# Spectral graph layers from a computed eigendecomposition, followed by an LSTM

A Trainium2 kernel in raw Bass, and a series of changes to it. Each change is traced through the code, then its result is given.

The kernel reduces a 256 by 256 matrix `A` to tridiagonal form in 256 Householder steps, grouped into `PHASES` that shrink the columns and row tiles in use, while `QT` collects the reflections. Eigenvalues are then searched by counting negative pivots over several rounds, eigenvectors go into `Z` and `ZT`, and `U` and `UT` are formed from them. Later loops over `PAIRS` take two batch chunks at a time through the graph layers and the LSTM gates. Each engine runs its own instruction stream: the tensor engine multiplies into eight PSUM banks, the scalar engine copies and activates, the vector engine does the step arithmetic. All order between them comes from explicit semaphore counts, and `Chain` keeps such a count for successive instructions of one engine.

## The inputs

The reference program's inputs, by name, type and shape:

~~~text
x: float32 [32, 256, 128]
adj: float32 [256, 256]
L0_gnn_W1: float32 [128, 128]
L0_gnn_b1: float32 [128]
L0_gnn_W2: float32 [128, 128]
L0_gnn_b2: float32 [128]
L1_gnn_Wg0: float32 [128, 128]
L1_gnn_bg0: float32 [128]
L1_gnn_Wg1: float32 [128, 128]
L1_gnn_bg1: float32 [128]
L1_gnn_Wih: float32 [4, 512, 128]
L1_gnn_Whh: float32 [4, 512, 128]
L1_gnn_bih: float32 [4, 512]
L1_gnn_bhh: float32 [4, 512]
~~~

## The kernel

This version passes the check below. Parts that the changes do not touch are left out, as marked.

~~~python
from contextlib import ExitStack
import concourse.bass as bass
from concourse import mybir
ALU = mybir.AluOpType
ACT = mybir.ActivationFunctionType
F32 = mybir.dt.float32
AX_X = mybir.AxisListType.X
P = 128
T = 2
N = T * P
LN_EPS = 1e-5
TINY = 1e-30
POINTS = 7
ROUNDS = 6
BIG = 1e38
FLOOR = 1e-37
DEFLATE = 8.0 * 2.0 ** -24
class Chain:
    def __init__(self, engine, sem, base=0):
        self.engine, self.sem, self.base, self.n = engine, sem, base, 0
    def post(self, ins):
        self.n += 1
        ins.then_inc(self.sem, 1)
    def wait(self, n):
        self.engine.wait_ge(self.sem, self.base + n)
    def __call__(self, ins):
        self.n += 1
        ins.then_inc(self.sem, 1)
        self.engine.wait_ge(self.sem, self.base + self.n)
def spectral_lstm_kernel(nc, x, adj, W1, b1, W2, b2, Wg0, bg0, Wg1, bg1, Wih, Whh, bih, bhh, out, DEBUG=None):
    B = x.shape[0]
    with ExitStack() as ctx:
        def sb(name, shape, dt=F32):
            return ctx.enter_context(nc.sbuf_tensor(name, shape, dt))
        def sem(name):
            return ctx.enter_context(nc.semaphore(name))
        banks = [ctx.enter_context(nc.psum_tensor(f"bank{i}", [P, 512], F32)) for i in range(8)]
        GR = 4
        H = P // 2
# ... lines 40 to 44 left out
        A = sb("A", [P, T, N + 1])
        I_vec = sb("I_vec", [P, T, N + 1])
        I_ = I_vec[:, :, 0:N]
# ... lines 48 to 52 left out
        QT = sb("QT", [P, T, N])
# ... lines 54 to 56 left out
        U = sb("U", [P, T, N])
        UT = sb("UT", [P, T, N])
        S = sb("S", [P, T, N])
        rowA = sb("rowA", [P, N])
        rowB = sb("rowB", [P, N])
        rowC = sb("rowC", [P, N])
        rowD = sb("rowD", [P, N])
        deg_col = sb("deg_col", [P, T])
        dinv_col = sb("dinv_col", [P, T])
        sr = sb("sr", [P, 2])
        sigma, root = sr[:, 0:1], sr[:, 1:2]
        signed_sr = sb("signed_sr", [P, 2])
        sgh = sb("sgh", [P, 1])
        minus_flag = sb("minus_flag", [P, 1])
        sm = sb("sm", [P, 8])
        NB = sb("NB", [P, N])
        junk = sb("junk", [P, T, N])
        Aa = sb("Aa", [P, T])
        below_next = sb("below_next", [P, T])
        VP = [sb(f"VP{i}", [P, 4, T]) for i in range(2)]
        parts_of = [sb(f"parts{i}", [P, 4, T]) for i in range(2)]
        base_col = sb("base_col", [P, T])
        col_A, col_I, col_below = (sb(n, [P, T]) for n in ("col_A", "col_I", "col_below"))
# ... lines 80 to 86 left out
        F = GR * POINTS
        GRID = H * F
# ... lines 89 to 114 left out
        Z = sb("Z", [P, T, N])
        ZT = sb("ZT", [P, T, N])
# ... lines 117 to 126 left out
        D = P
        C = B // 8
        CHUNKS = B // C
        CW = C * D
        xs = sb("xs", [P, T, B * D])
        G = sb("G", [P, T, B * D])
# ... lines 133 to 139 left out
        WT = [sb("WihT", [P, 16, P]), sb("WhhT", [P, 16, P])]
# ... lines 141 to 151 left out
        MV = sb("MV", [P, T, B, 2])
# ... lines 153 to 155 left out
        def tiles(flat):
            return flat.rearrange("p (t n) -> p t n", t=T)
        def sequences(flat):
            return flat.rearrange("p (c n) -> p c n", c=C)
# ... lines 160 to 176 left out
        JOBS = []
# ... lines 178 to 185 left out
        NJ = len(JOBS)
        GATES = [3 if s_ == 0 else 4 for _, s_, _, _, _ in JOBS]
        NG = sum(GATES)
        PAIRS = CHUNKS // 2
        def jobs_before(i, k, s):
            return i * 2 * NJ + 2 * k + s
        def acts_before(i, k, s):
            return i * 2 * NG + 2 * sum(GATES[:k]) + s * GATES[k]
        def prods_before(i, k, s):
            later = [2 if step else 0 for _, step, _, _, _ in JOBS]
            return i * 2 * sum(later) + 2 * sum(later[:k]) + s * later[k]
        def shaped(flat, shape):
            n = 1
            for k in shape:
                n *= k
            return flat[:, 0:n] if len(shape) == 1 else flat[:, 0:n].rearrange("p (c w) -> p c w", c=shape[0])
# ... lines 202 to 260 left out
        ZT_ready = sem("ZT_ready")
        ZT_saved = sem("ZT_saved")
        Uraw_ready = sem("Uraw_ready")
        Uraw_saved = sem("Uraw_saved")
        gram_ready = sem("gram_ready")
        gram_saved = sem("gram_saved")
        U_ready = sem("U_ready")
        U_saved = sem("U_saved")
        stored = sem("stored")
        PHASES = [(k * 32, (k + 1) * 32, k * 32) for k in range(8)]
        HH = (24, 21)
        def hh_before(j, t0):
            return j * HH[0] if t0 == 0 else j * HH[1] + P * (HH[0] - HH[1])
        def qtmp_before(j, t0):
            return j * 2 if t0 == 0 else j + P
        MS_FIRST = 2 * (P - 1) + 10
        MS_LINKS = MS_FIRST + 3
        QC = P // 4
        def pivots_done(i):
            return 2 + 2 * i
        CONSTS = 8 + POINTS
        block = ctx.enter_context(nc.Block())
        @block.sync
        def _(sp):
            sp.dma_start(adj_sb[:], adj.rearrange("(t p) n -> p t n", p=P)).then_inc(loaded_adj, 16)
            for dst, src in ((W1s, W1), (W2s, W2), (Wg0s, Wg0), (Wg1s, Wg1)):
                sp.dma_start(dst[:], src).then_inc(w_loaded, 16)
            sp.dma_start(b1_bc[:], b1.partition_broadcast(P)).then_inc(w_loaded, 16)
            sp.dma_start(b2_bc[:], b2.partition_broadcast(P)).then_inc(w_loaded, 16)
            for k in range(C):
                sp.dma_start(bg0_row[:, k, :], bg0.unsqueeze(0)).then_inc(w_loaded, 16)
            sp.dma_start(bg1_row[:], bg1.unsqueeze(0)).then_inc(w_loaded, 16)
            for w_, (src, bsrc) in enumerate(((Wih, bih), (Whh, bhh))):
                sp.dma_start(wstage[w_].rearrange("p (k d) -> p k d", k=16),
# ... lines 295 to 299 left out
            if not DEBUG:
                with sp.Fori(0, CHUNKS) as c:
                    sp.wait_ge(out_ready, (c + 1) * T * C)
                    for t in range(T):
                        sp.dma_start(out[bass.ds(c * C, C), t * P:(t + 1) * P, :].rearrange("b p d -> p b d"),
                                     xs[:, t, bass.ds(c * CW, CW)].rearrange("p (b d) -> p b d", b=C)
                                     ).then_inc(stored, 16)
                sp.wait_ge(stored, 16 * T * CHUNKS)
            if DEBUG:
                sp.wait_ge(U_saved, 2)
# ... lines 310 to 315 left out
                sp.dma_start(o[:, 1, 1024:1280], e_row[:]).then_inc(stored, 16)
                sp.dma_start(o[:, 0, 1280:1282], lo[:]).then_inc(stored, 16)
                sp.wait_ge(stored, 16 * 7)
        @block.gpsimd
        def _(pool):
# ... lines 321 to 328 left out
            nc.gpsimd.memset(VP[1][:], 0.0).then_inc(v_kept, 1)
            nc.gpsimd.memset(parts_of[1][:], 0.0).then_inc(nrv_ready, 1)
            link(nc.gpsimd.memset(ident[:], 0.0))
            nc.gpsimd.affine_select(out=ident[:], in_=ident[:], compare_op=ALU.not_equal, fill=1.0, base=0,
# ... lines 333 to 382 left out
        def _(act):
            act.wait_ge(consts, CONSTS)
            for k in range(8):
                act.wait_ge(wT_ready, k + 1)
                nc.scalar.activation(WT[k // 4][:, k % 4 * 4:k % 4 * 4 + 4, :].rearrange("p k d -> p (k d)"),
                                     banks[4 + k % 4][:, :], ACT.Copy).then_inc(wT_saved, 1)
            act.wait_ge(rsum_ready, 2)
            nc.scalar.activation(bias[:], banks[3][:, 256:272], ACT.Copy).then_inc(rsum_saved, 1)
            for k in range(2):
                nc.scalar.activation(rsum_row[:, k, :], banks[3][0:1, 0:N], ACT.Copy).then_inc(rsum_saved, 1)
            act.wait_ge(deg_ready, 1)
            nc.scalar.activation(rowC[:], rowB[:], ACT.Sqrt).then_inc(degroot_ready, 1)
            for j0, j1, c0 in PHASES:
                t0 = c0 // P
                with act.Fori(j0 // 2, j1 // 2) as half_j:
                    for odd in range(2):
                        n = act.snap(half_j * 2 + (odd + 1))
                        j = half_j * 2 + odd
                        act.wait_ge(sigma_ready, n)
                        nc.scalar.activation(root, sigma, ACT.Sqrt).then_inc(root_ready, 1)
                        act.wait_ge(A_done, n)
                        for src, dst in ((A, col_A), (I_vec, col_I), (below, col_below)):
                            nc.scalar.activation(dst[:, t0:T], src[:, t0:T, bass.ds(j + 1, 1)].squeeze(2),
                                                 ACT.Copy).then_inc(cols_ready, 1)
                        act.wait_ge(nrv_ready, n)
                        act.wait_ge(qrow_ready, act.snap(half_j * 2 + (odd + 2)))
                        act.wait_ge(QT_done, qtmp_before(j, t0) + 1)
                        for t in range(t0, T):
# ... lines 411 to 413 left out
            with act.Fori(0, CHUNKS) as c:
                for t in range(T):
                    nc.scalar.activation(xst[:, t, :], xs[:, t, bass.ds(c * CW, CW)], ACT.Copy).then_inc(xst_ready, 1)
                for t in range(T):
                    act.wait_ge(xT_ready, c * T + t + 1)
                    nc.scalar.activation(xT[:, t, :], banks[1 + t][:, :], ACT.Copy).then_inc(xT_saved, 1)
                for t in range(T):
                    act.wait_ge(G_ready, c * T + t + 1)
                    nc.scalar.activation(G[:, t, bass.ds(c * CW, CW)], banks[3 + t][:, :],
                                         ACT.Copy).then_inc(G_saved, 1)
            act.wait_ge(Znorm_ready, 1)
            nc.scalar.activation(zr[:, 0:2], nsq[:], ACT.Sqrt).then_inc(Zroot_ready, 1)
            with act.Fori(0, PAIRS) as i:
                for s in range(2):
                    for t in range(T):
                        act.wait_ge(aggb_ready, 1 + (i * 2 + s) * T + t + 1)
                        nc.scalar.activation(rls[s][:, t, :], rls[s][:, t, :], ACT.Relu).then_inc(relu_ready, 1)
                for s in range(2):
                    for t in range(T):
                        act.wait_ge(ur_ready, (i * 2 + s) * T + t + 1)
                        nc.scalar.activation(urTs[s][:, 2 * t:2 * t + 2, :].rearrange("p c n -> p (c n)"),
                                             banks[4 * s + 2 + t][:, :], ACT.Copy).then_inc(ur_saved, 1)
            act.wait_ge(x1_stats, 1)
            nc.scalar.activation(rsq[:], MV[:, :, :, 1], ACT.Sqrt, bias=eps_col[:, 0:1]).then_inc(x1_root, 1)
            with act.Fori(0, PAIRS) as i:
                for s in range(2):
                    if s == 0:
                        act.wait_ge(x1c_ready, (i + 1) * 2 * T * C)
                    for t in range(T):
                        nc.scalar.activation(x1c[s][:, t, :], xs[:, t, bass.ds(i * (2 * CW) + s * CW, CW)],
                                             ACT.Copy).then_inc(x1s_ready, 1)
                for s in range(2):
                    for t in range(T):
                        act.wait_ge(ax_ready, (i * 2 + s) * T + t + 1)
                        nc.scalar.activation(axT[s][:, 2 * t:2 * t + 2, :].rearrange("p c n -> p (c n)"),
                                             banks[4 * s + 2 + t][:, :], ACT.Copy).then_inc(ax_saved, 1)
                for s in range(2):
                    for t in range(T):
                        act.wait_ge(h1_ready, (i * 2 + s) * T + t + 1)
                        nc.scalar.activation(h1[s][:, t, :], banks[4 * s + t][:, :], ACT.Relu).then_inc(h1_saved, 1)
                for s in range(2):
                    for t in range(T):
                        act.wait_ge(ah_ready, (i * 2 + s) * T + t + 1)
                        nc.scalar.activation(ahT[s][:, 2 * t:2 * t + 2, :].rearrange("p c n -> p (c n)"),
                                             banks[4 * s + 2 + t][:, :], ACT.Copy).then_inc(ah_saved, 1)
                for s in range(2):
                    for t in range(T):
                        act.wait_ge(h2_ready, (i * 2 + s) * T + t + 1)
                        nc.scalar.activation(hc[s][:, 2 * t:2 * t + 2, :].rearrange("p c n -> p (c n)"),
                                             banks[4 * s + t][:, :], ACT.Relu).then_inc(h2_saved, 1)
                for k, (wd, step, _, _, shape) in enumerate(JOBS):
                    for s in range(2):
# ... lines 466 to 481 left out
        def _(pe):
# ... lines 483 to 504 left out
            def over_rows(out_ap, lhs, rhs, t0):
                for t in range(t0, T):
                    ins = nc.tensor.matmul(out_ap, lhs(t), rhs(t), start=(t == t0), stop=(t == T - 1))
                return ins
# ... lines 509 to 514 left out
            ins.then_inc(rsum_ready, 1)
            nc.tensor.transpose(banks[3][:, 256:272], bstage[:, 0, :], ident[0:16, 0:16]).then_inc(rsum_ready, 1)
            pe.wait_ge(rsum_saved, 3)
            for j0, j1, c0 in PHASES:
                t0, w = c0 // P, N - c0
                with pe.Fori(j0 // 2, j1 // 2) as half_j:
                    for odd in range(2):
                        n = pe.snap(half_j * 2 + (odd + 1))
                        j = half_j * 2 + odd
                        pe.wait_ge(a_ready, n)
                        over_rows(banks[odd][:, 0:w + 1], lambda t: I_vec[:, t, N:N + 1].to_broadcast([P, P]),
                                  lambda t: I_vec[:, t, c0:N + 1], t0).then_inc(arow_ready, 1)
                        pe.wait_ge(v_kept, n)
                        pe.wait_ge(QT_done, qtmp_before(j, t0) + 1)
                        over_rows(banks[5][:, 0:N], lambda t: VP[1 - odd][:, 0, t:t + 1].to_broadcast([P, P]),
                                  lambda t: QT[:, t, :], t0).then_inc(qrow_ready, 1)
                        pe.wait_ge(p_ready, n)
                        over_rows(banks[2][:, 0:w + 1], lambda t: VP[odd][:, 1, t:t + 1].to_broadcast([P, P]),
                                  lambda t: I_vec[:, t, c0:N + 1], t0).then_inc(prow_ready, 1)
            pe.wait_ge(diag_ready, 1)
            for t in range(T):
                ins = nc.tensor.matmul(banks[0][:, 0:N], ones[:], msk[:, t, :], start=(t == 0), stop=(t == T - 1))
            ins.then_inc(drow_ready, 1)
            pe.wait_ge(QT_done, qtmp_before(N, 1) + 1)
            pe.wait_ge(w_loaded, 16 * (7 + C))
            with pe.Fori(0, CHUNKS) as c:
# ... lines 541 to 546 left out
                for t in range(T):
# ... lines 548 to 553 left out
                    ins.then_inc(G_ready, 1)
            pe.wait_ge(G_saved, 1 + CHUNKS * T)
            def search_products(n):
                pe.wait_ge(last_ready, n)
                nc.tensor.matmul(banks[6][:, 0:F], swap[:], last[:], start=True, stop=True).then_inc(partner_ready, 1)
                pe.wait_ge(count_ready, n)
                nc.tensor.matmul(banks[7][:, 0:F], pair[:], cnt[:], start=True, stop=True).then_inc(total_ready, 1)
            search_products(1)
            pe.wait_ge(spread_ready, 1)
            for k in range(4):
                nc.tensor.matmul(banks[k][:, 0:GRID // 4], ones[:],
                                 spread_cnt[:, k * (H // 4):(k + 1) * (H // 4), :].rearrange("p h f -> p (h f)"),
                                 start=True, stop=True).then_inc(allcnt_ready, 1)
            with pe.Fori(0, ROUNDS - 1) as r:
                search_products(pe.snap(r + 2))
            pe.wait_ge(q_ready, 1)
            for k in range(2):
                nc.tensor.matmul(banks[6 + k][:, :], swap[:], q4[:, k * 512:(k + 1) * 512], start=True,
                                 stop=True).then_inc(qswap_ready, 1)
            pe.wait_ge(amax_ready, 2)
            nc.tensor.matmul(banks[0][:, 0:2], ones[:], pv[:, 0:2], start=True, stop=True).then_inc(alam_ready, 1)
            pe.wait_ge(Z_ready, T)
            for t in range(T):
# ... lines 577 to 580 left out
            def square(bank, lhsT, rhs):
                for m in range(T):
                    for k in range(T):
                        ins = nc.tensor.matmul(banks[bank][:, m * N:(m + 1) * N], lhsT[:, k, m * P:(m + 1) * P],
                                               rhs[:, k, :], start=(k == 0), stop=(k == T - 1))
                return ins
            square(2, QT, ZT).then_inc(Uraw_ready, 1)
            square(3, ZT, QT).then_inc(Uraw_ready, 1)
            pe.wait_ge(Uraw_saved, 2)
            square(4, U, U).then_inc(gram_ready, 1)
            pe.wait_ge(gram_saved, 1)
            square(5, UT, Xp).then_inc(U_ready, 1)
            square(6, Xp, UT).then_inc(U_ready, 1)
            pe.wait_ge(U_saved, 2)
            with pe.Fori(0, PAIRS) as i:
                pe.wait_ge(aggb_ready, 1 + i * (2 * T))
                for s in range(2):
                    for m in range(T):
                        for k in range(T):
                            ins = nc.tensor.matmul(banks[4 * s + m][:, :], U[:, k, m * P:(m + 1) * P],
                                                   G[:, k, bass.ds(i * (2 * CW) + s * CW, CW)], start=(k == 0),
                                                   stop=(k == T - 1))
                        ins.then_inc(agg_ready, 1)
                pe.wait_ge(y_used, 1 + i * (2 * T))
                for s in range(2):
                    pe.wait_ge(relu_ready, (i * 2 + s + 1) * T)
                    for b in range(C):
                        o = banks[4 * s + 2 + b // 2][:, b % 2 * N:(b % 2 + 1) * N]
                        for k in range(T):
                            ins = nc.tensor.matmul(o, rls[s][:, k, b * P:(b + 1) * P], UT[:, k, :], start=(k == 0),
                                                   stop=(k == T - 1))
                        if b % 2:
                            ins.then_inc(ur_ready, 1)
                for s in range(2):
                    pe.wait_ge(ur_saved, (i * 2 + s + 1) * T)
                    for t in range(T):
                        for b in range(C):
                            ins = nc.tensor.matmul(banks[4 * s + 2 + t][:, b * P:(b + 1) * P],
                                                   urTs[s][:, b, t * P:(t + 1) * P], W2s[:], start=True, stop=True)
                        ins.then_inc(y_ready, 1)
            def gate_products(k, s, which, rhs, start, stop):
                wd, step, _, _, shape = JOBS[k]
                for g_ in (0, 2, 1, 3):
                    if g_ == 1 and step == 0:
                        continue
                    ins = nc.tensor.matmul(shaped(banks[4 * s + g_][:, :], shape),
                                           WT[which][:, 4 * (wd - 1) + g_, :], rhs, start=start, stop=stop)
                return ins
            def times_adj(src, s, done):
                for b in range(C):
                    o = banks[4 * s + 2 + b // 2][:, b % 2 * N:(b % 2 + 1) * N]
                    for k in range(T):
                        ins = nc.tensor.matmul(o, src[:, k, b * P:(b + 1) * P], adjT[:, k, :], start=(k == 0),
                                               stop=(k == T - 1))
                    if b % 2:
                        ins.then_inc(done, 1)
            with pe.Fori(0, PAIRS) as i:
# ... lines 638 to 655 left out
                for s in range(2):
                    pe.wait_ge(ah_saved, (i * 2 + s + 1) * T)
                    for t in range(T):
                        nc.tensor.matmul(banks[4 * s + t][:, :], bg1_row[:], rsum_row[:].rearrange("o c n -> o (c n)"),
                                         start=True, stop=False)
                        nc.tensor.matmul(banks[4 * s + t][:, :], Wg1s[:],
                                         ahT[s][:, 2 * t:2 * t + 2, :].rearrange("p c n -> p (c n)"),
                                         start=False, stop=True).then_inc(h2_ready, 1)
                for k, (wd, step, seq, _, shape) in enumerate(JOBS):
                    for s in range(2):
# ... lines 666 to 684 left out
        def _(dve):
            V = nc.vector
# ... lines 687 to 701 left out
            link(V.scalar_tensor_tensor(out=rowA[:], in0=banks[2][:, 0:N], scalar=2.0, in1=rowD[:],
                                        op0=ALU.mult, op1=ALU.subtract))
            V.tensor_scalar(rowB[:], rowA[:], TINY, None, ALU.max).then_inc(deg_ready, 1)
            dve.wait_ge(degroot_ready, 1)
            link(V.reciprocal(rowD[:], rowC[:]))
# ... lines 707 to 725 left out
            for j0, j1, c0 in PHASES:
                t0, w = c0 // P, N - c0
                ts = slice(t0, T)
                with dve.Fori(j0 // 2, j1 // 2) as half_j:
                    for odd in range(2):
# ... lines 731 to 739 left out
                        dve.wait_ge(arow_ready, n)
                        V.tensor_scalar(sigma, arow[:, w:w + 1], TINY, None, ALU.max).then_inc(sigma_ready, 1)
                        hh.post(V.tensor_scalar(a_lead, arow[:, lead], 1.0, None, ALU.mult))
                        def times_column(t):
                            hh.post(V.tensor_tensor_reduce(out=junk[:, t, 0:w], in0=A[:, t, c0:N], in1=arow[:, 0:w],
                                                           scale=1.0, scalar=0.0, op0=ALU.mult, op1=ALU.add,
                                                           accum_out=Aa[:, t:t + 1]))
                        times_column(t0)
                        hh.wait(1)
                        hh.post(V.tensor_scalar(sgh[:], a_lead, 0.0, -0.5, ALU.is_ge, ALU.add))
                        at_sgh = hh.n
                        dve.wait_ge(root_ready, n)
                        hh.post(V.reciprocal(sm[:, 0:1], root))
                        hh.wait(at_sgh)
                        hh.post(V.tensor_tensor(signed_sr[:], sr[:], sgh[:].to_broadcast([P, 2]), ALU.mult))
                        at_signed = hh.n
                        if t0 == 0:
                            times_column(1)
                        hh.wait(at_signed)
                        hh.post(V.scalar_tensor_tensor(out=nb, in0=sm[:, 0:1], scalar=signed_sr[:, 0:1],
                                                       in1=signed_sr[:, 1:2], op0=ALU.mult, op1=ALU.add))
                        at_nb = hh.n
                        hh.post(V.tensor_scalar(minus_flag[:], sigma, TINY, -1.0, ALU.is_gt, ALU.mult))
                        dve.wait_ge(cols_ready, 3 * n)
                        hh.wait(at_nb)
                        V.scalar_tensor_tensor(out=vec_col[:, ts], in0=col_I[:, ts], scalar=nb, in1=vec_col[:, ts],
                                               op0=ALU.mult, op1=ALU.add).then_inc(v_ready, 1)
                        V.scalar_tensor_tensor(out=vp[:, 1, ts], in0=col_A[:, ts], scalar=nb, in1=Aa[:, ts],
                                               op0=ALU.mult, op1=ALU.add).then_inc(p_ready, 1)
                        hh.post(V.scalar_tensor_tensor(out=sm[:, 2:3], in0=a_lead, scalar=nb, in1=sigma,
                                                       op0=ALU.mult, op1=ALU.add))
                        at_h = hh.n
                        dve.wait_ge(v_ready, n)
                        dve.wait_ge(qrow_ready, n)
                        V.tensor_scalar(vp[:, 0, ts], vec_col[:, ts], 1.0, None, ALU.mult).then_inc(v_kept, 1)
                        hh.wait(at_h)
                        hh.post(V.reciprocal(sm[:, 3:4], sm[:, 2:3]))
                        at_rh = hh.n
                        hh.post(V.tensor_tensor(v_lead, a_lead, nb, ALU.add))
                        dve.wait_ge(p_ready, n)
                        dve.wait_ge(v_kept, n + 1)
                        hh.post(V.tensor_tensor(vp[:, 2:4, ts], vp[:, 0:2, ts],
                                                col_below[:, ts].unsqueeze(1).to_broadcast([P, 2, T - t0]), ALU.mult))
                        hh.wait(at_rh)
                        hh.post(V.tensor_tensor(sm[:, 4:5], sm[:, 3:4], minus_flag[:], ALU.mult))
                        at_minus = hh.n
                        hh.post(V.tensor_tensor(base_col[:, ts], col_A[:, ts], col_below[:, ts], ALU.mult))
                        minus_rh = sm[:, 4:5]
                        dve.wait_ge(qtmp_ready, 1 + qtmp_before(j, t0))
                        hh.wait(at_minus)
                        V.tensor_tensor(parts[:, :, ts], vp[:, :, ts], minus_rh.unsqueeze(2).to_broadcast([P, 4, T - t0]),
                                        ALU.mult).then_inc(nrv_ready, 1)
                        hh.post(V.tensor_tensor(sm[:, 6:7], v_lead, minus_rh, ALU.mult))
                        dve.wait_ge(nrv_ready, n + 1)
                        hh.post(V.scalar_tensor_tensor(out=base_col[:, ts], in0=parts[:, 3, ts], scalar=v_lead,
                                                       in1=base_col[:, ts], op0=ALU.mult, op1=ALU.add))
                        hh.post(V.tensor_scalar(arow[:, lead], v_lead, 1.0, None, ALU.mult))
                        at_lead = hh.n
                        hh.wait(at_lead - 2)
                        dve.wait_ge(prow_ready, n)
                        hh.post(V.tensor_scalar(sm[:, 7:8], prow[:, w:w + 1], sm[:, 6:7], prow[:, lead], ALU.mult,
                                                ALU.add))
                        at_k = hh.n
                        hh.post(V.tensor_tensor(sm[:, 5:6], prow[:, w:w + 1], minus_rh, ALU.mult))
                        at_g = hh.n
                        hh.wait(at_k)
                        V.scalar_tensor_tensor(out=vec_col[:, ts], in0=parts[:, 2, ts], scalar=sm[:, 7:8],
                                               in1=base_col[:, ts], op0=ALU.mult, op1=ALU.add).then_inc(a_ready, 1)
                        hh.post(V.tensor_scalar(NB[:, bass.ds(j, 1)], nb, 1.0, None, ALU.mult))
                        hh.wait(at_g)
                        hh.post(V.scalar_tensor_tensor(out=s2[:, ts], in0=parts[:, 0, ts], scalar=sm[:, 5:6],
                                                       in1=parts[:, 1, ts], op0=ALU.mult, op1=ALU.add))
                        first = hh.n
                        for t in range(t0, T):
                            hh.post(V.scalar_tensor_tensor(out=A[:, t, c0:N], in0=prow[:, 0:w],
                                                           scalar=parts[:, 0, t:t + 1], in1=A[:, t, c0:N],
                                                           op0=ALU.mult, op1=ALU.add))
                        for t in range(t0, T):
                            hh.wait(first + 1 + t - t0)
                            ins = V.scalar_tensor_tensor(out=A[:, t, c0:N], in0=arow[:, 0:w],
                                                         scalar=s2[:, t:t + 1], in1=A[:, t, c0:N],
                                                         op0=ALU.mult, op1=ALU.add)
                            if t < T - 1:
                                hh.post(ins)
                        ins.then_inc(A_done, 1)
                        assert hh.n == HH[t0], (t0, hh.n)
            dve.wait_ge(A_done, 1 + N)
            V.tensor_tensor(msk[:], A[:, :, 0:N], I_, ALU.mult).then_inc(diag_ready, 1)
# ... lines 828 to 846 left out
                                        op0=ALU.mult, op1=ALU.add))
            link(V.scalar_tensor_tensor(out=width[:], in0=sm[:, 5:6], scalar=2e-5, in1=width[:],
                                        op0=ALU.mult, op1=ALU.add))
            for g in range(GR):
                link(V.tensor_scalar(lo[:, g:g + 1], sm[:, 4:5], 1.0, None, ALU.mult))
            link(V.tensor_tensor_scan(out=steps_row[:], data0=ones[:, 0:F], data1=ones[:, 0:F], initial=0.0,
                                      op0=ALU.add, op1=ALU.bypass))
            link(V.tensor_scalar(sm[:, 0:1], eigidx[:, 0:1], float(F), None, ALU.mult))
            link(V.tensor_scalar(steps_row[:], steps_row[:], sm[:, 0:1], 1.0 / (GRID + 1), ALU.add, ALU.mult))
            link(V.memset(dd[:, 0:1], 0.0))
            link(V.memset(e2d[:, 0:1], 0.0))
            link(V.tensor_copy(dd[0:H, :], d_row[0:H, :]))
            link(V.tensor_copy(dd[H:P, :], d_row[H:P, ::-1]))
            link(V.tensor_copy(e2d[0:H, 1:N], e2s[0:H, 1:N]))
            link(V.tensor_copy(e2d[H:P, 1:N], e2s[H:P, N - 1:0:-1]))
            V.tensor_scalar(pts[:], steps_row[:], width[:, 0:1], lo[:, 0:1], ALU.mult, ALU.add).then_inc(pts_ready, 1)
            def pivots(chain, steps, shifted, pivot, width_, quarter=None):
                for i in range(1, steps):
                    if quarter and i % QC == 0:
                        quarter(i // QC)
                    chain(V.reciprocal(inv[:, 0:width_], pivot(i - 1)))
                    chain(V.scalar_tensor_tensor(out=pivot(i), in0=inv[:, 0:width_], scalar=e2d[:, i:i + 1],
                                                 in1=shifted(i), op0=ALU.mult, op1=ALU.add))
            def count_below(ms, n, cells):
# ... lines 871 to 874 left out
                pivots(ms, P, lambda i: dx[:, i, :], lambda i: q[:, i, :], F,
                       lambda c: dve.wait_ge(dx_ready, 3 * (n - 1) + c))
                V.tensor_scalar(last[:], q[:, P - 1, :], -BIG, BIG, ALU.max, ALU.min).then_inc(last_ready, 1)
                dve.wait_ge(last_ready, n)
                ms.post(V.tensor_scalar(q[:, 3 * QC:P, :], q[:, 3 * QC:P, :], 0.0, None, ALU.is_lt))
                ms.post(V.tensor_scalar(gneg[:], last[:], 0.0, None, ALU.is_lt))
                ms.wait(ms.n - 1)
                dve.wait_ge(negative_ready, n)
                ms(V.tensor_reduce(cnt[:], q[:, 2 * QC:P, :].rearrange("p n f -> p f n"), AX_X, ALU.add))
# ... lines 884 to 893 left out
            def step_up(ms):
                ms(V.scalar_tensor_tensor(out=lo[:], in0=moved[:], scalar=width[:, 0:1], in1=lo[:],
                                          op0=ALU.mult, op1=ALU.add))
# ... lines 897 to 899 left out
            V.tensor_tensor(spread_cnt[:], banks[7][:, 0:F].unsqueeze(1).to_broadcast([P, H, F]),
                            ident[:, 0:H].unsqueeze(2).to_broadcast([P, H, F]), ALU.mult).then_inc(spread_ready, 1)
            for k in range(4):
                dve.wait_ge(allcnt_ready, k + 1)
# ... lines 904 to 984 left out
            K = N // 16 - 1
# ... lines 986 to 993 left out
            def spread(row):
                return row.unsqueeze(1).to_broadcast([P, T, K])
            def every16(first):
                return slice(first, first + 16 * (K - 1) + 1, 16)
            zat = lambda o: Z[:, :, every16(16 + o)]
# ... lines 999 to 1075 left out
            def over_batches(tile):
                return tile.unsqueeze(1).to_broadcast([P, C, D])
            STATS = 2 * T * C + T + 1
            with dve.Fori(0, PAIRS) as i:
                for s in range(2):
                    for t in range(T):
                        dve.wait_ge(agg_ready, (i * 2 + s) * T + t + 1)
                        V.tensor_tensor(rls[s][:, t, :].rearrange("p (c d) -> p c d", c=C),
                                        banks[4 * s + t][:, :].rearrange("p (c d) -> p c d", c=C),
                                        over_batches(b1_bc[:]), ALU.add).then_inc(aggb_ready, 1)
                for s in range(2):
                    net = Chain(dve, net_link, before + (i * 2 + s) * (T + STATS))
                    for t in range(T):
                        dve.wait_ge(y_ready, (i * 2 + s) * T + t + 1)
                        here = xs[:, t, bass.ds(i * (2 * CW) + s * CW, CW)]
                        V.tensor_tensor(xw1[s][:, t, :], here, banks[4 * s + 2 + t][:, :], ALU.add).then_inc(y_used, 1)
                        dve.wait_ge(y_used, 1 + (i * 2 + s) * T + t + 1)
                        here = xw1[s][:, t, :].rearrange("p (c d) -> p c d", c=C)
# ... lines 1094 to 1146 left out
_INS = ['x', 'adj', 'L0_gnn_W1', 'L0_gnn_b1', 'L0_gnn_W2', 'L0_gnn_b2', 'L1_gnn_Wg0', 'L1_gnn_bg0', 'L1_gnn_Wg1',
        'L1_gnn_bg1', 'L1_gnn_Wih', 'L1_gnn_Whh', 'L1_gnn_bih', 'L1_gnn_bhh']
def kernel(**inputs):
# ... lines 1150 to 1155 left out
    for name in _INS:
        a = _np.ascontiguousarray(inputs[name])
        arrays[f"in_{name}_dram"] = a
        args.append(nc.dram_tensor(f"in_{name}_dram", a.shape, _mybir.dt.from_np(a.dtype), kind="ExternalInput").ap())
    args.append(nc.dram_tensor("out_0_dram", inputs['x'].shape, F32, kind="ExternalOutput").ap())
# ... lines 1161 to 1164 left out
~~~

## The check

Each version is built for the chip and then run in the instruction-level simulator with its race detector on. The run must end, and the outputs must be finite and agree with the reference within bounds. A version can fail by a data race (a PSUM bank conflict among them), a semaphore race, a deadlock, NaN or inf, wrong values, a read of memory that it has not written, or a refusal by the build. The simulator fills memory that was never written with NaN and refuses most reads of bytes that still belong to an earlier tile.

## Change 1, to the kernel above

~~~diff
--- before.py
+++ after.py
@@ -787,9 +787,8 @@
                         minus_rh = sm[:, 4:5]
                         dve.wait_ge(qtmp_ready, 1 + qtmp_before(j, t0))
                         hh.wait(at_minus)
-                        V.tensor_tensor(parts[:, :, ts], vp[:, :, ts], minus_rh.unsqueeze(2).to_broadcast([P, 4, T - t0]),
-                                        ALU.mult).then_inc(nrv_ready, 1)
-                        hh.post(V.tensor_tensor(sm[:, 6:7], v_lead, minus_rh, ALU.mult))
+                        V.tensor_scalar(parts[:, :, ts], vp[:, :, ts], minus_rh, None, ALU.mult).then_inc(nrv_ready, 1)
+                        hh.post(V.tensor_scalar(sm[:, 6:7], v_lead, minus_rh, None, ALU.mult))
                         dve.wait_ge(nrv_ready, n + 1)
                         hh.post(V.scalar_tensor_tensor(out=base_col[:, ts], in0=parts[:, 3, ts], scalar=v_lead,
                                                        in1=base_col[:, ts], op0=ALU.mult, op1=ALU.add))
@@ -853,6 +852,7 @@
                                       op0=ALU.add, op1=ALU.bypass))
             link(V.tensor_scalar(sm[:, 0:1], eigidx[:, 0:1], float(F), None, ALU.mult))
             link(V.tensor_scalar(steps_row[:], steps_row[:], sm[:, 0:1], 1.0 / (GRID + 1), ALU.add, ALU.mult))
+            link(V.tensor_scalar(pts[:], steps_row[:], width[:, 0:1], lo[:, 0:1], ALU.mult, ALU.add))
             link(V.memset(dd[:, 0:1], 0.0))
             link(V.memset(e2d[:, 0:1], 0.0))
             link(V.tensor_copy(dd[0:H, :], d_row[0:H, :]))
~~~

The change multiplies `parts` and `sm[:, 6:7]` by `minus_rh` with `tensor_scalar` instead of a broadcast `tensor_tensor`, and adds a linked write of `pts` ahead of the existing one. Two things are to be checked: whether `minus_rh` is complete in `sm[:, 4:5]` before either instruction reads it as a scalar, and whether every wait on the `link` chain's semaphore still counts right with one more link.

`minus_rh` is `sm[:, 4:5]`, written by the post that `at_minus = hh.n` records: number 13 of a step with `t0` 0, number 12 with `t0` 1. `hh.wait(at_minus)` stands before both changed instructions, and `v_lead` is two posts older. The `base_col` product posted afterwards cannot stand in for it in the count, since the Trainium skill's page "PSUM — Partial Sum Buffer" calls the VectorE queue strict FIFO. A `[P, 1]` fp32 column is a legal scalar operand and multiplies the same elements as the broadcast did. Each instruction still makes one increment, so a step ends at 24 or 21 as `HH` asserts.

`link`, whose definition is left out, is called as a `Chain` is: a call raises `self.n`, attaches one increment and waits for `self.base + self.n`. The new call stands outside any `Fori`, so increments and all later waits rise by one together. It reads `steps_row`, `width` and `lo` after their linked writes. The later write of `pts` has the same operands, and of the two only it increments `pts_ready`, so the values handed over are unchanged.

Verdict: it passes the check.

Result: the version passed the check.

## Change 2, to the kernel above

~~~diff
--- before.py
+++ after.py
@@ -527,7 +527,7 @@
                         pe.wait_ge(v_kept, n)
                         pe.wait_ge(QT_done, qtmp_before(j, t0) + 1)
                         over_rows(banks[5][:, 0:N], lambda t: VP[1 - odd][:, 0, t:t + 1].to_broadcast([P, P]),
-                                  lambda t: QT[:, t, :], t0).then_inc(qrow_ready, 1)
+                                  lambda t: QT[:, t, :], 0).then_inc(qrow_ready, 1)
                         pe.wait_ge(p_ready, n)
                         over_rows(banks[2][:, 0:w + 1], lambda t: VP[odd][:, 1, t:t + 1].to_broadcast([P, P]),
                                   lambda t: I_vec[:, t, c0:N + 1], t0).then_inc(prow_ready, 1)
@@ -805,17 +805,19 @@
                         hh.wait(at_k)
                         V.scalar_tensor_tensor(out=vec_col[:, ts], in0=parts[:, 2, ts], scalar=sm[:, 7:8],
                                                in1=base_col[:, ts], op0=ALU.mult, op1=ALU.add).then_inc(a_ready, 1)
-                        hh.post(V.tensor_scalar(NB[:, bass.ds(j, 1)], nb, 1.0, None, ALU.mult))
-                        hh.wait(at_g)
-                        hh.post(V.scalar_tensor_tensor(out=s2[:, ts], in0=parts[:, 0, ts], scalar=sm[:, 5:6],
-                                                       in1=parts[:, 1, ts], op0=ALU.mult, op1=ALU.add))
                         first = hh.n
                         for t in range(t0, T):
                             hh.post(V.scalar_tensor_tensor(out=A[:, t, c0:N], in0=prow[:, 0:w],
                                                            scalar=parts[:, 0, t:t + 1], in1=A[:, t, c0:N],
                                                            op0=ALU.mult, op1=ALU.add))
+                            if t == t0:
+                                hh.wait(at_g)
+                                hh.post(V.scalar_tensor_tensor(out=s2[:, ts], in0=parts[:, 0, ts],
+                                                               scalar=sm[:, 5:6], in1=parts[:, 1, ts],
+                                                               op0=ALU.mult, op1=ALU.add))
+                        hh.post(V.tensor_scalar(NB[:, bass.ds(j, 1)], nb, 1.0, None, ALU.mult))
                         for t in range(t0, T):
-                            hh.wait(first + 1 + t - t0)
+                            hh.wait(first + 2 + t - t0)
                             ins = V.scalar_tensor_tensor(out=A[:, t, c0:N], in0=arow[:, 0:w],
                                                          scalar=s2[:, t:t + 1], in1=A[:, t, c0:N],
                                                          op0=ALU.mult, op1=ALU.add)
~~~

The change sums the `qrow_ready` product over row tiles from 0 instead of `t0`, and moves the `s2` and `NB` instructions in among the updates of `A`. Two things are to be checked: whether `hh.wait(first + 2 + t - t0)` covers `s2` and tile `t`'s first update of `A`, and whether `VP[1 - odd][:, 0, 0:1]` contributes only what the product needs once `t0` is 1.

With `t0` 0, `first` is 19: tile 0's first update is post 20, `s2` 21, tile 1's first update 22, `NB` 23. The second updates wait for 21 and 22. With `t0` 1, `first` is 18, the update is 19, `s2` 20, and the wait is for 20. The totals stay 24 and 21, so this place holds.

From step 128 on, `t0` is 1 and `ts` is `slice(1, 2)`, so `V.tensor_scalar(vp[:, 0, ts], ...)` writes only column 1. The buffers alternate by `odd`, so column 0 of `VP[0]` still holds step 126. That vector received `nb` through `col_I`, column 127 of the identity, whose one lies in row 127: tile 0.

Step 129 reads `VP[0]` as `VP[1 - odd]`. Its sum over `t` = 0 and 1 joins step 128's tile 1 with step 126's row 127, adding a multiple of `QT[127, :]` to `banks[5]`. Every later odd step does the same. The reflections collected in `QT` are wrong, and `square(2, QT, ZT)` carries the error towards `U` and the output.

Verdict: it gives wrong values.

Result: the version gave wrong values.

~~~text
output 0 (32, 256, 128): relative error 1.420e+00 (under 2e-2 is asked for); farthest at (8, 41, 81): -4.425386428833008 for 2.9452786445617676
~~~

## Change 3, on top of change 1

~~~diff
--- before.py
+++ after.py
@@ -67,7 +67,7 @@
         sigma, root = sr[:, 0:1], sr[:, 1:2]
         signed_sr = sb("signed_sr", [P, 2])
         sgh = sb("sgh", [P, 1])
-        minus_flag = sb("minus_flag", [P, 1])
+        flag = sb("flag", [P, 1])
         sm = sb("sm", [P, 8])
         NB = sb("NB", [P, N])
         junk = sb("junk", [P, T, N])
@@ -267,7 +267,7 @@
         U_ready = sem("U_ready")
         U_saved = sem("U_saved")
         stored = sem("stored")
-        PHASES = [(k * 32, (k + 1) * 32, k * 32) for k in range(8)]
+        PHASES = [(k * 64, (k + 1) * 64, k * 64) for k in range(4)]
         HH = (24, 21)
         def hh_before(j, t0):
             return j * HH[0] if t0 == 0 else j * HH[1] + P * (HH[0] - HH[1])
@@ -592,32 +592,28 @@
             square(5, UT, Xp).then_inc(U_ready, 1)
             square(6, Xp, UT).then_inc(U_ready, 1)
             pe.wait_ge(U_saved, 2)
-            with pe.Fori(0, PAIRS) as i:
-                pe.wait_ge(aggb_ready, 1 + i * (2 * T))
-                for s in range(2):
-                    for m in range(T):
-                        for k in range(T):
-                            ins = nc.tensor.matmul(banks[4 * s + m][:, :], U[:, k, m * P:(m + 1) * P],
-                                                   G[:, k, bass.ds(i * (2 * CW) + s * CW, CW)], start=(k == 0),
-                                                   stop=(k == T - 1))
-                        ins.then_inc(agg_ready, 1)
-                pe.wait_ge(y_used, 1 + i * (2 * T))
-                for s in range(2):
-                    pe.wait_ge(relu_ready, (i * 2 + s + 1) * T)
+            with pe.Fori(0, CHUNKS) as c:
+                pe.wait_ge(aggb_ready, 1 + c * T)
+                for m in range(T):
+                    for k in range(T):
+                        ins = nc.tensor.matmul(banks[m][:, :], U[:, k, m * P:(m + 1) * P],
+                                               G[:, k, bass.ds(c * CW, CW)], start=(k == 0), stop=(k == T - 1))
+                    ins.then_inc(agg_ready, 1)
+                pe.wait_ge(relu_ready, (c + 1) * T)
+                for b in range(C):
+                    o = banks[2 + b // 2][:, b % 2 * N:(b % 2 + 1) * N]
+                    for k in range(T):
+                        ins = nc.tensor.matmul(o, rl[:, k, b * P:(b + 1) * P], UT[:, k, :], start=(k == 0),
+                                               stop=(k == T - 1))
+                    if b % 2:
+                        ins.then_inc(ur_ready, 1)
+                pe.wait_ge(ur_saved, (c + 1) * T)
+                pe.wait_ge(y_used, 1 + c * T)
+                for t in range(T):
                     for b in range(C):
-                        o = banks[4 * s + 2 + b // 2][:, b % 2 * N:(b % 2 + 1) * N]
-                        for k in range(T):
-                            ins = nc.tensor.matmul(o, rls[s][:, k, b * P:(b + 1) * P], UT[:, k, :], start=(k == 0),
-                                                   stop=(k == T - 1))
-                        if b % 2:
-                            ins.then_inc(ur_ready, 1)
-                for s in range(2):
-                    pe.wait_ge(ur_saved, (i * 2 + s + 1) * T)
-                    for t in range(T):
-                        for b in range(C):
-                            ins = nc.tensor.matmul(banks[4 * s + 2 + t][:, b * P:(b + 1) * P],
-                                                   urTs[s][:, b, t * P:(t + 1) * P], W2s[:], start=True, stop=True)
-                        ins.then_inc(y_ready, 1)
+                        ins = nc.tensor.matmul(banks[4 + t][:, b * P:(b + 1) * P], urT[:, b, t * P:(t + 1) * P],
+                                               W2s[:], start=True, stop=True)
+                    ins.then_inc(y_ready, 1)
             def gate_products(k, s, which, rhs, start, stop):
                 wd, step, _, _, shape = JOBS[k]
                 for g_ in (0, 2, 1, 3):
@@ -751,7 +747,7 @@
                         dve.wait_ge(root_ready, n)
                         hh.post(V.reciprocal(sm[:, 0:1], root))
                         hh.wait(at_sgh)
-                        hh.post(V.tensor_tensor(signed_sr[:], sr[:], sgh[:].to_broadcast([P, 2]), ALU.mult))
+                        hh.post(V.tensor_scalar(signed_sr[:], sr[:], sgh[:, 0:1], None, ALU.mult))
                         at_signed = hh.n
                         if t0 == 0:
                             times_column(1)
@@ -759,7 +755,7 @@
                         hh.post(V.scalar_tensor_tensor(out=nb, in0=sm[:, 0:1], scalar=signed_sr[:, 0:1],
                                                        in1=signed_sr[:, 1:2], op0=ALU.mult, op1=ALU.add))
                         at_nb = hh.n
-                        hh.post(V.tensor_scalar(minus_flag[:], sigma, TINY, -1.0, ALU.is_gt, ALU.mult))
+                        hh.post(V.tensor_scalar(flag[:], sigma, TINY, None, ALU.is_gt))
                         dve.wait_ge(cols_ready, 3 * n)
                         hh.wait(at_nb)
                         V.scalar_tensor_tensor(out=vec_col[:, ts], in0=col_I[:, ts], scalar=nb, in1=vec_col[:, ts],
@@ -781,7 +777,7 @@
                         hh.post(V.tensor_tensor(vp[:, 2:4, ts], vp[:, 0:2, ts],
                                                 col_below[:, ts].unsqueeze(1).to_broadcast([P, 2, T - t0]), ALU.mult))
                         hh.wait(at_rh)
-                        hh.post(V.tensor_tensor(sm[:, 4:5], sm[:, 3:4], minus_flag[:], ALU.mult))
+                        hh.post(V.tensor_scalar(sm[:, 4:5], sm[:, 3:4], flag[:, 0:1], -1.0, ALU.mult, ALU.mult))
                         at_minus = hh.n
                         hh.post(V.tensor_tensor(base_col[:, ts], col_A[:, ts], col_below[:, ts], ALU.mult))
                         minus_rh = sm[:, 4:5]
@@ -852,7 +848,6 @@
                                       op0=ALU.add, op1=ALU.bypass))
             link(V.tensor_scalar(sm[:, 0:1], eigidx[:, 0:1], float(F), None, ALU.mult))
             link(V.tensor_scalar(steps_row[:], steps_row[:], sm[:, 0:1], 1.0 / (GRID + 1), ALU.add, ALU.mult))
-            link(V.tensor_scalar(pts[:], steps_row[:], width[:, 0:1], lo[:, 0:1], ALU.mult, ALU.add))
             link(V.memset(dd[:, 0:1], 0.0))
             link(V.memset(e2d[:, 0:1], 0.0))
             link(V.tensor_copy(dd[0:H, :], d_row[0:H, :]))
~~~

The change halves the number of `PHASES`, uses `flag` and `tensor_scalar`, drops the linked `pts` write, and rewrites the tensor engine's `PAIRS` loop over `CHUNKS`. Two things are to be checked: whether each phase's `c0` and `t0` still cover all columns its steps need, and whether that loop's buffers, banks and wait order agree with the scalar and vector engines' loops over `rls` and `urTs`.

`PHASES` becomes (0, 64, 0), (64, 128, 64), (128, 192, 128), (192, 256, 192), with `t0` 0, 0, 1, 1 and `w` 256, 192, 128, 64. Every step has `j` at or above `c0`, and `t0` still changes at step 128, so this place holds.

In the other place the tensor engine goes chunk by chunk while the scalar and vector engines keep `PAIRS`. On its first trip the tensor engine raises `agg_ready` to 2. The vector engine adds the bias for `s` = 0, raising `aggb_ready` from 1 to 3, and then needs `agg_ready` 3 for `s` = 1. The scalar engine makes two Relus, so `relu_ready` is 2, and its third needs `aggb_ready` 4. The tensor engine passes `relu_ready` 2, raises `ur_ready` to 2 and waits for `ur_saved` 2.

The scalar engine's first `ur_saved` comes after all four Relus. Those need the vector engine, which needs `agg_ready` 3, which the tensor engine makes only on its second trip. The circle closes. The `y` products would also go to `banks[4 + t]` where `banks[4 * s + 2 + t]` is read, but they stand behind the blocked wait.

Verdict: it deadlocks.

Result: the version deadlocked.

~~~text
DeadlockException: Deadlock detected!
simulate(): machine quiescent with 7 timeline(s) still parked — deadlock:
  Core 0: DVE waits for PE, PE waits for ACT, ACT waits for DVE.
  The program has branches, so an instruction said to be still to come may never run.
  Core 0: DVE is stuck at I-5585 (TensorTensor, kernel.py:1078): agg_ready (Sem115) is 2 and must be >= 3. PE I-1237 (Matmult, kernel.py:599) adds 1 on each pass of its loop, and PE is stuck in that loop at I-1254; 1 more instruction would add to it.
  Core 0: PE is stuck at I-1254 (EventSemaphore, just before kernel.py:614): ur_saved (Sem119) is 0 and must be >= 2. ACT I-618 (Activation, kernel.py:434) would add 1, but comes 4 instructions after I-610, where ACT is stuck; 3 more instructions would add to it.
[cut]
~~~

## Change 4, on top of change 1

~~~diff
--- before.py
+++ after.py
@@ -67,7 +67,7 @@
         sigma, root = sr[:, 0:1], sr[:, 1:2]
         signed_sr = sb("signed_sr", [P, 2])
         sgh = sb("sgh", [P, 1])
-        minus_flag = sb("minus_flag", [P, 1])
+        flag = sb("flag", [P, 1])
         sm = sb("sm", [P, 8])
         NB = sb("NB", [P, N])
         junk = sb("junk", [P, T, N])
@@ -267,7 +267,7 @@
         U_ready = sem("U_ready")
         U_saved = sem("U_saved")
         stored = sem("stored")
-        PHASES = [(k * 32, (k + 1) * 32, k * 32) for k in range(8)]
+        PHASES = [(k * 64, (k + 1) * 64, k * 64) for k in range(4)]
         HH = (24, 21)
         def hh_before(j, t0):
             return j * HH[0] if t0 == 0 else j * HH[1] + P * (HH[0] - HH[1])
@@ -277,7 +277,7 @@
         MS_LINKS = MS_FIRST + 3
         QC = P // 4
         def pivots_done(i):
-            return 2 + 2 * i
+            return 2 + 4 * i
         CONSTS = 8 + POINTS
         block = ctx.enter_context(nc.Block())
         @block.sync
@@ -423,16 +423,14 @@
                                          ACT.Copy).then_inc(G_saved, 1)
             act.wait_ge(Znorm_ready, 1)
             nc.scalar.activation(zr[:, 0:2], nsq[:], ACT.Sqrt).then_inc(Zroot_ready, 1)
-            with act.Fori(0, PAIRS) as i:
-                for s in range(2):
-                    for t in range(T):
-                        act.wait_ge(aggb_ready, 1 + (i * 2 + s) * T + t + 1)
-                        nc.scalar.activation(rls[s][:, t, :], rls[s][:, t, :], ACT.Relu).then_inc(relu_ready, 1)
-                for s in range(2):
-                    for t in range(T):
-                        act.wait_ge(ur_ready, (i * 2 + s) * T + t + 1)
-                        nc.scalar.activation(urTs[s][:, 2 * t:2 * t + 2, :].rearrange("p c n -> p (c n)"),
-                                             banks[4 * s + 2 + t][:, :], ACT.Copy).then_inc(ur_saved, 1)
+            with act.Fori(0, CHUNKS) as c:
+                for t in range(T):
+                    act.wait_ge(aggb_ready, 1 + c * T + t + 1)
+                    nc.scalar.activation(rl[:, t, :], rl[:, t, :], ACT.Relu).then_inc(relu_ready, 1)
+                for t in range(T):
+                    act.wait_ge(ur_ready, c * T + t + 1)
+                    nc.scalar.activation(urT[:, 2 * t:2 * t + 2, :].rearrange("p c n -> p (c n)"),
+                                         banks[2 + t][:, :], ACT.Copy).then_inc(ur_saved, 1)
             act.wait_ge(x1_stats, 1)
             nc.scalar.activation(rsq[:], MV[:, :, :, 1], ACT.Sqrt, bias=eps_col[:, 0:1]).then_inc(x1_root, 1)
             with act.Fori(0, PAIRS) as i:
@@ -751,7 +749,7 @@
                         dve.wait_ge(root_ready, n)
                         hh.post(V.reciprocal(sm[:, 0:1], root))
                         hh.wait(at_sgh)
-                        hh.post(V.tensor_tensor(signed_sr[:], sr[:], sgh[:].to_broadcast([P, 2]), ALU.mult))
+                        hh.post(V.tensor_scalar(signed_sr[:], sr[:], sgh[:, 0:1], None, ALU.mult))
                         at_signed = hh.n
                         if t0 == 0:
                             times_column(1)
@@ -759,7 +757,7 @@
                         hh.post(V.scalar_tensor_tensor(out=nb, in0=sm[:, 0:1], scalar=signed_sr[:, 0:1],
                                                        in1=signed_sr[:, 1:2], op0=ALU.mult, op1=ALU.add))
                         at_nb = hh.n
-                        hh.post(V.tensor_scalar(minus_flag[:], sigma, TINY, -1.0, ALU.is_gt, ALU.mult))
+                        hh.post(V.tensor_scalar(flag[:], sigma, TINY, None, ALU.is_gt))
                         dve.wait_ge(cols_ready, 3 * n)
                         hh.wait(at_nb)
                         V.scalar_tensor_tensor(out=vec_col[:, ts], in0=col_I[:, ts], scalar=nb, in1=vec_col[:, ts],
@@ -781,7 +779,7 @@
                         hh.post(V.tensor_tensor(vp[:, 2:4, ts], vp[:, 0:2, ts],
                                                 col_below[:, ts].unsqueeze(1).to_broadcast([P, 2, T - t0]), ALU.mult))
                         hh.wait(at_rh)
-                        hh.post(V.tensor_tensor(sm[:, 4:5], sm[:, 3:4], minus_flag[:], ALU.mult))
+                        hh.post(V.tensor_scalar(sm[:, 4:5], sm[:, 3:4], flag[:, 0:1], -1.0, ALU.mult, ALU.mult))
                         at_minus = hh.n
                         hh.post(V.tensor_tensor(base_col[:, ts], col_A[:, ts], col_below[:, ts], ALU.mult))
                         minus_rh = sm[:, 4:5]
@@ -852,7 +850,6 @@
                                       op0=ALU.add, op1=ALU.bypass))
             link(V.tensor_scalar(sm[:, 0:1], eigidx[:, 0:1], float(F), None, ALU.mult))
             link(V.tensor_scalar(steps_row[:], steps_row[:], sm[:, 0:1], 1.0 / (GRID + 1), ALU.add, ALU.mult))
-            link(V.tensor_scalar(pts[:], steps_row[:], width[:, 0:1], lo[:, 0:1], ALU.mult, ALU.add))
             link(V.memset(dd[:, 0:1], 0.0))
             link(V.memset(e2d[:, 0:1], 0.0))
             link(V.tensor_copy(dd[0:H, :], d_row[0:H, :]))
~~~

The change halves the number of `PHASES`, uses `flag` and `tensor_scalar`, drops the linked `pts` write, alters `pivots_done`, and runs the scalar engine's `rl` and `urT` loop over `CHUNKS`. Two things are to be checked: whether `pivots_done(i)` equals the increments posted when its waiters need them, and whether that loop's buffers, banks and order agree with the other engines' `PAIRS` loops.

`pivots` makes two `chain` calls for each `i` from 1 to 127, so with two earlier links the count after row `i` is 2 + 2`i`. The changed `pivots_done(i)` returns 2 + 4`i`. In `count_below` the vector engine turns, of the rows it sums next, only `q[:, 3 * QC:P, :]` into flags, then waits for `negative_ready` and sums `q[:, 2 * QC:P, :]`. Rows 64 to 95 must therefore be flagged by the helper behind `negative_ready`, and row 95 may be overwritten only after row 96's reciprocal has read it. That point is `pivots_done(96)`: 386, where 194 links stand.

At its wait the vector engine has made 2 + 254 + 2 = 258 links, and a whole round makes no more than `MS_LINKS`, 267. The helper needs 386 before it signals; the vector engine needs the signal before it adds another link. Neither moves, and the tensor engine stays at `count_ready`.

The scalar engine's `CHUNKS` loop is a second fault: its second trip reads `banks[2 + t]`, while the pair's second products lie in banks 6 and 7. The tensor engine reaches its matching loop only after `search_products(1)`, so the search stops first.

Verdict: it deadlocks.

Result: the version deadlocked.

~~~text
DeadlockException: Deadlock detected!
simulate(): machine quiescent with 31 timeline(s) still parked — deadlock:
  core 0 I-1141: parked on DeviceAcquire { device: Engine { engine: PE, component: WAIT_STAGE }, role: OTHER, parts: DeviceParts { mask: 65535, mode: 0 } }
  core 0 I-1141: parked on SemWait { wait: SyncWait { sync_type: semaphore, id: 166, ant_name: Some("count_ready"), wait_mode: sem_ge_imm, wait_value: Some(1), wait_reg: None }, receive_overhead_ns: 29 }
  core 0 I-1143: parked on DeviceAcquire { device: Engine { engine: PE, component: WAIT_STAGE }, role: OTHER, parts: DeviceParts { mask: 65535, mode: 0 } }
  core 0 I-1144: parked on DeviceAcquire { device: Engine { engine: PE, component: WAIT_STAGE }, role: OTHER, parts: DeviceParts { mask: 65535, mode: 0 } }
[cut]
~~~

## Change 5, to the kernel above

~~~diff
--- before.py
+++ after.py
@@ -805,17 +805,19 @@
                         hh.wait(at_k)
                         V.scalar_tensor_tensor(out=vec_col[:, ts], in0=parts[:, 2, ts], scalar=sm[:, 7:8],
                                                in1=base_col[:, ts], op0=ALU.mult, op1=ALU.add).then_inc(a_ready, 1)
-                        hh.post(V.tensor_scalar(NB[:, bass.ds(j, 1)], nb, 1.0, None, ALU.mult))
-                        hh.wait(at_g)
-                        hh.post(V.scalar_tensor_tensor(out=s2[:, ts], in0=parts[:, 0, ts], scalar=sm[:, 5:6],
-                                                       in1=parts[:, 1, ts], op0=ALU.mult, op1=ALU.add))
                         first = hh.n
                         for t in range(t0, T):
                             hh.post(V.scalar_tensor_tensor(out=A[:, t, c0:N], in0=prow[:, 0:w],
                                                            scalar=parts[:, 0, t:t + 1], in1=A[:, t, c0:N],
                                                            op0=ALU.mult, op1=ALU.add))
+                            if t == t0:
+                                hh.wait(at_g)
+                                hh.post(V.scalar_tensor_tensor(out=s2[:, ts], in0=parts[:, 0, ts],
+                                                               scalar=sm[:, 5:6], in1=parts[:, 1, ts],
+                                                               op0=ALU.mult, op1=ALU.add))
+                        hh.post(V.tensor_scalar(NB[:, bass.ds(j, 1)], nb, 1.0, None, ALU.mult))
                         for t in range(t0, T):
-                            hh.wait(first + 1 + t - t0)
+                            hh.wait(first + 2 + t - t0)
                             ins = V.scalar_tensor_tensor(out=A[:, t, c0:N], in0=arow[:, 0:w],
                                                          scalar=s2[:, t:t + 1], in1=A[:, t, c0:N],
                                                          op0=ALU.mult, op1=ALU.add)
~~~

The change moves the `s2` instruction behind the first update of `A` and the `NB` copy behind all of those updates, and raises by one what the wait before the second updates adds to `first`. Two things are to be checked: whether `hh.wait(first + 2 + t - t0)` covers `s2` and tile `t`'s first update for both values of `t0`, and whether `nb` keeps its value until the `NB` copy has read it.

With `t0` 0, the `sm[:, 5:6]` product is post 19, so `first` is 19. Then come tile 0's first update as 20, `s2` as 21, tile 1's first update as 22 and `NB` as 23. The second updates wait for 21 and 22, which include `s2` and the tile's own first update. With `t0` 1, `first` is 18, the update 19, `s2` 20, `NB` 21, and the single wait is for 20. The Trainium skill's page "PSUM — Partial Sum Buffer" calls the VectorE queue strict FIFO, so a count names the oldest posts. `hh.wait(at_g)` still precedes `s2`, and the totals stay 24 and 21.

`nb` is written again by the following step's `out=nb` at the earliest. That line stands behind `hh.wait(1)`, and `hh_before` starts the next step's counts 24 or 21 higher. Reaching them takes every post of this step, the `NB` copy included. The copy thus reads the step's own `nb` and stores it in its own column `j`; after the last step it also stands ahead of the update that raises `A_done`.

Verdict: it passes the check.

Result: the version passed the check.

## Change 6, on top of change 1

~~~diff
--- before.py
+++ after.py
@@ -67,7 +67,7 @@
         sigma, root = sr[:, 0:1], sr[:, 1:2]
         signed_sr = sb("signed_sr", [P, 2])
         sgh = sb("sgh", [P, 1])
-        minus_flag = sb("minus_flag", [P, 1])
+        flag = sb("flag", [P, 1])
         sm = sb("sm", [P, 8])
         NB = sb("NB", [P, N])
         junk = sb("junk", [P, T, N])
@@ -267,7 +267,7 @@
         U_ready = sem("U_ready")
         U_saved = sem("U_saved")
         stored = sem("stored")
-        PHASES = [(k * 32, (k + 1) * 32, k * 32) for k in range(8)]
+        PHASES = [(k * 64, (k + 1) * 64, k * 64) for k in range(4)]
         HH = (24, 21)
         def hh_before(j, t0):
             return j * HH[0] if t0 == 0 else j * HH[1] + P * (HH[0] - HH[1])
@@ -751,7 +751,7 @@
                         dve.wait_ge(root_ready, n)
                         hh.post(V.reciprocal(sm[:, 0:1], root))
                         hh.wait(at_sgh)
-                        hh.post(V.tensor_tensor(signed_sr[:], sr[:], sgh[:].to_broadcast([P, 2]), ALU.mult))
+                        hh.post(V.tensor_scalar(signed_sr[:], sr[:], sgh[:, 0:1], None, ALU.mult))
                         at_signed = hh.n
                         if t0 == 0:
                             times_column(1)
@@ -759,7 +759,7 @@
                         hh.post(V.scalar_tensor_tensor(out=nb, in0=sm[:, 0:1], scalar=signed_sr[:, 0:1],
                                                        in1=signed_sr[:, 1:2], op0=ALU.mult, op1=ALU.add))
                         at_nb = hh.n
-                        hh.post(V.tensor_scalar(minus_flag[:], sigma, TINY, -1.0, ALU.is_gt, ALU.mult))
+                        hh.post(V.tensor_scalar(flag[:], sigma, TINY, None, ALU.is_gt))
                         dve.wait_ge(cols_ready, 3 * n)
                         hh.wait(at_nb)
                         V.scalar_tensor_tensor(out=vec_col[:, ts], in0=col_I[:, ts], scalar=nb, in1=vec_col[:, ts],
@@ -781,7 +781,7 @@
                         hh.post(V.tensor_tensor(vp[:, 2:4, ts], vp[:, 0:2, ts],
                                                 col_below[:, ts].unsqueeze(1).to_broadcast([P, 2, T - t0]), ALU.mult))
                         hh.wait(at_rh)
-                        hh.post(V.tensor_tensor(sm[:, 4:5], sm[:, 3:4], minus_flag[:], ALU.mult))
+                        hh.post(V.tensor_scalar(sm[:, 4:5], sm[:, 3:4], flag[:, 0:1], -1.0, ALU.mult, ALU.mult))
                         at_minus = hh.n
                         hh.post(V.tensor_tensor(base_col[:, ts], col_A[:, ts], col_below[:, ts], ALU.mult))
                         minus_rh = sm[:, 4:5]
@@ -852,7 +852,6 @@
                                       op0=ALU.add, op1=ALU.bypass))
             link(V.tensor_scalar(sm[:, 0:1], eigidx[:, 0:1], float(F), None, ALU.mult))
             link(V.tensor_scalar(steps_row[:], steps_row[:], sm[:, 0:1], 1.0 / (GRID + 1), ALU.add, ALU.mult))
-            link(V.tensor_scalar(pts[:], steps_row[:], width[:, 0:1], lo[:, 0:1], ALU.mult, ALU.add))
             link(V.memset(dd[:, 0:1], 0.0))
             link(V.memset(e2d[:, 0:1], 0.0))
             link(V.tensor_copy(dd[0:H, :], d_row[0:H, :]))
~~~

The change makes four `PHASES` of 64 columns out of eight of 32, replaces `minus_flag` by `flag` with the sign applied later through `tensor_scalar`, and drops the linked `pts` write. Two things are to be checked: whether each phase's `c0`, `w` and `t0` cover all columns and row tiles its steps need, and whether `flag` and `sgh` are complete before they are read as scalars.

The four entries start at columns 0, 64, 128 and 192, giving `t0` 0, 0, 1, 1 and `w` 256, 192, 128, 64. A step `j` lies between `c0` and `c0 + 63`, so the range `c0:N` holds columns `j` to 255, among them column `j + 1`, which the step copies, except at step 255, where that is the extra column 256. Row tile 0 is dropped at step 128, where the leading row is 129. There `qtmp_before` gives 256 by either formula and `hh_before` gives 3072 by either. The printed loops of the tensor, scalar and vector engines all read `PHASES`, and their counts follow `n`, or `j` and `t0`, not the width of the phase. The widest product is 257 fp32 columns, inside one bank.

`sgh` is post 3 and `hh.wait(at_sgh)` precedes its read; `root_ready` covers `sr`. `flag` is post 8 with `t0` 0 and post 7 with `t0` 1, while `hh.wait(at_rh)` asks for 10 or 9. Multiplying by `flag` and then by -1.0 gives the former product. The remaining write of `pts` reads operands that linked instructions have finished, and it still raises `pts_ready`.

Verdict: it passes the check.

Result: the version passed the check.
